# A change to a kernel

A Trainium2 kernel in raw Bass. Each change is traced through the code before it is run; then its result is given, and at the end why.

## The inputs

From the reference program:

~~~python
kernel_name = 'mk_xattn_ffn_d4_seqx_r8_367e93'
~~~

The reference program's inputs, by name, type and shape:

~~~text
x: float32 [4, 512, 128]
ctx_1024: float32 [4, 77, 128]
mask_BxS2_bf1: bool [4, 77]
mask_Bx1xSxS2_fk1: float32 [4, 1, 512, 77]
mask_BxS2_bk0: bool [4, 77]
L0_xattn_Wq: float32 [128, 128]
L0_xattn_bq: float32 [128]
L0_xattn_Wk: float32 [128, 128]
L0_xattn_bk: float32 [128]
L0_xattn_Wv: float32 [128, 128]
L0_xattn_bv: float32 [128]
L0_xattn_Wo: float32 [128, 128]
L0_xattn_bo: float32 [128]
L0_ffn_Wg: float32 [128, 8]
L0_ffn_gamma: float32 [8, 128]
L0_ffn_beta: float32 [8, 128]
L0_ffn_W1: float32 [8, 128, 512]
L0_ffn_b1: float32 [8, 512]
L0_ffn_W2: float32 [8, 512, 128]
L0_ffn_b2: float32 [8, 128]
L1_xattn_ln_x_g: float32 [128]
L1_xattn_ln_x_b: float32 [128]
L1_xattn_ln_l_g: float32 [128]
L1_xattn_ln_l_b: float32 [128]
L1_xattn_qn_g: float32 [64]
L1_xattn_kn_g: float32 [64]
L1_xattn_Wq: float32 [128, 1024]
L1_xattn_Wkv: float32 [128, 2048]
L1_xattn_Wout: float32 [1024, 128]
L1_xattn_bout: float32 [128]
L1_ffn_router_w: float32 [8, 128]
L1_ffn_actor_w1: float32 [50, 128]
L1_ffn_actor_b1: float32 [50]
L1_ffn_actor_w2: float32 [6, 50]
L1_ffn_actor_b2: float32 [6]
L1_ffn_gate_w: float32 [8, 336, 128]
L1_ffn_up_w: float32 [8, 336, 128]
L1_ffn_down_w: float32 [8, 128, 336]
L2_xattn_wq: float32 [128, 128]
L2_xattn_bq: float32 [128]
L2_xattn_wk: float32 [128, 128]
L2_xattn_bk: float32 [128]
L2_xattn_wv: float32 [128, 128]
L2_xattn_bv: float32 [128]
L2_xattn_wo: float32 [128, 128]
L2_xattn_bo: float32 [128]
L2_ffn_P_w: float32 [64, 128]
L2_ffn_U1: float32 [12, 64]
L2_ffn_U2: float32 [12, 64]
L2_ffn_U3: float32 [12, 64]
L2_ffn_W1: float32 [12, 512, 128]
L2_ffn_W2: float32 [12, 128, 512]
L2_ffn_b2: float32 [12, 128]
L3_xattn_ln_gamma: float32 [128]
L3_xattn_ln_beta: float32 [128]
L3_xattn_Wq: float32 [128, 512]
L3_xattn_Wkv: float32 [128, 1024]
L3_xattn_Wout: float32 [512, 128]
L3_ffn_router_w: float32 [128, 8]
L3_ffn_router_b: float32 [8]
L3_ffn_sw1: float32 [128, 256]
L3_ffn_sb1: float32 [256]
L3_ffn_sw2: float32 [256, 128]
L3_ffn_sb2: float32 [128]
L3_ffn_rw1: float32 [8, 128, 256]
L3_ffn_rb1: float32 [8, 256]
L3_ffn_rw2: float32 [8, 256, 128]
L3_ffn_rb2: float32 [8, 128]
~~~

## The kernel

This version passes the check below. Parts that the changes do not touch are left out, as marked.

~~~python
import math
from collections import namedtuple
from contextlib import ExitStack
import concourse.bass as bass
from concourse import mybir
F32 = mybir.dt.float32
F32R = mybir.dt.float32r
U8 = mybir.dt.uint8
U32 = mybir.dt.uint32
ALU = mybir.AluOpType
ACT = mybir.ActivationFunctionType
AX = mybir.AxisListType
P = 128
BATCH, SEQ, KEYS = 4, 512, 77
TILES = BATCH * SEQ // P
# ... lines 16 to 24 left out
class Core:
    def __init__(self, nc, ctx, dram, layers):
        self.nc, self.ctx, self.dram, self.layers = nc, ctx, dram, layers
        self.ps = ctx.enter_context(nc.psum_tensor("banks", [P, 8, 512], F32))
# ... lines 29 to 45 left out
    def sb(self, ctx, name, shape, dt=F32):
        return ctx.enter_context(self.nc.sbuf_tensor(f"sb_{name}", shape, dt))
# ... lines 48 to 80 left out
def constants(c, norm, fetch):
# ... lines 82 to 84 left out
    early = c.ctx.enter_context(ExitStack())
    made = LatentContext(c, early)
# ... lines 87 to 136 left out
    return made, early
# ... lines 138 to 157 left out
class Norm:
    def __init__(self, c, tag, turn, early=3, inner_eps=None, gain=None, shift=None, split=False):
        self.early = early
        self.c, self.split, self.inner_eps, self.gain, self.shift = c, split, inner_eps, gain, shift
# ... lines 162 to 209 left out
    def turn(self, pe, b, bank):
        pe.wait_ge(self.staged, b + 1)
        for t in range(TPB):
            ins = pe.transpose(self.c.ps[:, bank, t * P:(t + 1) * P], self.stage[:, b % HALVES, t, :], self.c.ident[:])
        ins.then_inc(self.turned, 1)
# ... lines 215 to 227 left out
    def wait(self, eng, b=BATCH - 1):
# ... lines 229 to 234 left out
def cross_attention(c, norm, fetch, nxt, tag, H, D, score_scale, mask):
    nc, ps = c.nc, c.ps
    FB = H * D // P
    HB = H // FB
    GROUP = 4
    COLS = P // GROUP if FB == 1 else D
    GROUPS = H // GROUP
    PROBS = TPB
    biased = split = FB == 1
    on_pe = split and mask == "scaled"
    def masked_on_pe(n):
        return on_pe and n < TILES and n % 2 == 1
    with ExitStack() as ctx:
# ... lines 248 to 250 left out
        kdiag = c.sb(ctx, f"{tag}_kdiag", [P, BATCH, FB, HB, KEYS], F32R if split else F32)
        if split:
# ... lines 253 to 281 left out
        PV, Y, Q = (6, 7, (6, 6)) if split else (5, 6, (7, 4))
        if split:
# ... lines 284 to 291 left out
        AHEAD, SCORES_AT = 3, GROUPS - 2 if split else GROUPS
        def later(n, k):
            return 0 <= n + k < TILES
        with nc.Block() as block:
# ... lines 296 to 301 left out
            def _(pool):
# ... lines 303 to 330 left out
                if split:
                    low_keys(0)
                if split:
# ... lines 334 to 336 left out
                if split:
# ... lines 338 to 340 left out
                for n in range(TILES):
                    if split and n % TPB == 2 and n // TPB + 1 < BATCH:
# ... lines 343 to 346 left out
                    if split and n in (3, 6):
                        low_keys(n // 3 + 1)
                    if biased and n == 4:
                        norm.wait(pool)
                        add_bias(HALVES)
            @block.tensor
            def _(pe):
                fetch.wait(pe, "w")
                for j in range(FB):
                    pe.matmul(ps[:, K_AT[j], 0:BATCH * KEYS], wk[:, j * P:(j + 1) * P], c.ctxT[:].rearrange("p b k -> p (b k)"),
                              start=True, stop=True).then_inc(k_done, 1)
                for b in range(BATCH):
                    if FB > 1:
                        pe.wait_ge(kT_ready, b + 1)
                    at = ps[0:KEYS, V_AT, b * P:(b + 1) * P] if FB == 1 else ps[0:KEYS, V_AT[b], :]
                    pe.matmul(at, c.ctxT[:, b, :], wv[:], start=True, stop=True).then_inc(v_done, 1)
                def queries(b, j):
                    if j >= 2:
                        pe.wait_ge(q_ready, b * FB + j - 1)
                    pe.matmul(ps[:, Q[j % 2], :], wq[:, j * P:(j + 1) * P], c.normT[:, b * SEQ:(b + 1) * SEQ], start=True, stop=True).then_inc(q_done, 1)
                def wait_scores_read(n):
                    if mask is None or masked_on_pe(n):
                        pe.wait_ge(shifted, n + 1)
                    else:
                        pe.wait_ge(masked, masks_added(n) + 1)
                def scores(n):
                    b, i = n // TPB, n % TPB
                    if i == 0 and split:
                        pe.wait_ge(kdiag_low_ready, b + 1)
                        pe.wait_ge(q_low_ready, b + 1)
                    elif i == 0:
                        pe.wait_ge(q_ready, b * FB + FB)
                    if i == 0:
                        pe.wait_ge(kdiag_ready, (b + 1) * FB)
                    if n > 0:
                        wait_scores_read(n - 1)
                    t = i * P
                    keys = kdiag[:, b:b + 1]
                    if split:
                        high, low = (x[:, b:b + 1].rearrange("p b j (g h) k -> p (b j g) (h k)", g=BANKS) for x in (kdiag, kdiag_low))
                        for g in range(BANKS):
                            last = split_product(pe, ps[:, g, 0:H // BANKS * KEYS], (q_high[:, b % HALVES, t:t + P], q_low[:, b % HALVES, t:t + P]),
                                                 (high[:, g], low[:, g]), stop=not masked_on_pe(n))
                        if masked_on_pe(n):
                            if n == 1:
                                pe.wait_ge(eye_ready, 1)
                            pe.wait_ge(mask_parted, n // 2 + 1)
                            for x in (mask_high, mask_low):
                                for g in range(BANKS):
                                    last = pe.matmul(ps[:, g, 0:H // BANKS * KEYS], eye[:], x[:, n // 2, :], start=False, stop=x is mask_low)
                    else:
                        for j in range(FB):
                            last = pe.matmul(ps[:, j // 2, j % 2 * HB * KEYS:(j % 2 + 1) * HB * KEYS], qT[:, b % HALVES, j, t:t + P],
                                             keys[:, :, j].rearrange("p b h k -> p (b h k)"), start=True, stop=True)
                    last.then_inc(scored, 1)
                def turn(n, g):
                    pe.wait_ge(normed, n * 2 + g * 2 // GROUPS + 1)
                    if g >= 2:
                        pe.wait_ge(turn_read, n * GROUPS + g - 1)
                    for a in range(GROUP):
                        h = g * GROUP + a
                        last = pe.transpose(ps[0:KEYS, TURN + g % 2, a * P:(a + 1) * P], prob[:, n % PROBS, h * KEYS:(h + 1) * KEYS], c.ident[:])
                    last.then_inc(turned, 1)
                def product(n, g):
                    if n == 0 and g == 0 and biased:
                        pe.wait_ge(v_ready, GROUP)
                    pe.wait_ge(turn_read, n * GROUPS + g + 1)
                    for a in range(GROUP):
                        h = g * GROUP + a
                        if FB == 1:
                            last = pe.matmul(ps[a * COLS:(a + 1) * COLS, PV, 0:P], v_all[:, n // TPB, h, :], probT[:, h, :], start=(g == 0), stop=(g == GROUPS - 1))
                        else:
                            last = pe.matmul(ps[h % 2 * D:(h % 2 + 1) * D, PV, h // 2 * P:(h // 2 + 1) * P], v_all[:, n // TPB, h, :], probT[:, h, :], start=True, stop=True)
                    if g == GROUPS - 1:
                        last.then_inc(pv_done, 1)
                def output(n):
                    pe.wait_ge(mixed_ready, n + 1)
                    pe.wait_ge(y_added, n + 1)
                    for j in range(FB):
                        last = pe.matmul(ps[:, Y, 0:P], mixedT[:, j * P:(j + 1) * P], wo[:, j, :], start=(j == 0), stop=(j == FB - 1))
                    last.then_inc(y_done, 1)
                def tile(n):
                    project = list(range(FB)) if n % TPB == 0 and later(n, TPB) else []
                    def next_queries():
                        if project:
                            queries(n // TPB + 1, project.pop(0))
                    next_queries()
                    turn(n, 0)
# ... lines 435 to 450 stand in the diff
                for j in range(FB):
                    queries(0, j)
                if split:
                    keep_busy(pe, c, TURN, 10)
                for n in range(AHEAD):
                    scores(n)
                    if n == 0 and split:
                        keep_busy(pe, c, TURN, 10)
                    if n == 1:
                        norm.turn(pe, 2, TURN)
                        norm.turn(pe, 3, TURN + 1)
                        if split:
                            keep_busy(pe, c, PV, 12)
                norm.wait(pe)
                for n in range(TILES):
# ... lines 466 to 471 stand in the diff
                if biased:
                    act.wait_ge(k_done, 1)
                    act.activation(kT[:, 0, :], ps[:, K_AT[0], 0:BATCH * KEYS], ACT.Identity, bias=c.vec(f"{tag}_bk")).then_inc(kT_ready, 1)
                    act.wait_ge(kT_ready, 1)
                    act.activation(kT_high[:], kT[:], ACT.Copy).then_inc(k_high_ready, 1)
                    if on_pe:
                        fetch.wait(act, "mask")
                        act.activation(mask_raw[:], masks, ACT.Copy, scale=-1e9).then_inc(mask_scaled, 1)
                else:
                    for j in range(FB):
                        act.wait_ge(k_done, j + 1)
                        act.activation(kT[:, j, :], ps[:, K_AT[j], 0:BATCH * KEYS], ACT.Copy).then_inc(kT_ready, 1)
                    for b in range(BATCH):
                        act.wait_ge(v_done, b + 1)
                        act.activation(v_all[:, b].rearrange("k h v -> k (h v)"), ps[0:KEYS, V_AT[b], :], ACT.Copy).then_inc(v_ready, 1)
                norm.roots(act, norm.early, BATCH)
                def queries(b, j):
                    act.wait_ge(q_done, b * FB + j + 1)
                    if biased:
                        act.activation(qT[:, b % HALVES, j, :], ps[:, Q[j % 2], :], ACT.Identity, bias=bq[:], scale=score_scale).then_inc(q_ready, 1)
                    else:
                        act.activation(qT[:, b % HALVES, j, :], ps[:, Q[j % 2], :], ACT.Copy, scale=score_scale).then_inc(q_ready, 1)
                def high_queries(b):
                    act.wait_ge(q_ready, b + 1)
                    act.activation(q_high[:, b % HALVES], qT[:, b % HALVES, 0, :], ACT.Copy).then_inc(q_high_ready, 1)
                def exps(n):
                    act.wait_ge(shifted, n + 1)
                    act.activation(prob[:, n % PROBS, :], prob[:, n % PROBS, :], ACT.Exp).then_inc(exped, 1)
                def group_turned(n, g):
                    act.wait_ge(turned, n * GROUPS + g + 1)
                    act.activation(probT[:, g * GROUP:(g + 1) * GROUP, :].rearrange("k h t -> k (h t)"), ps[0:KEYS, TURN + g % 2, :], ACT.Copy).then_inc(turn_read, 1)
                def mixed(n):
                    act.wait_ge(pv_done, n + 1)
                    act.activation(mixedT[:], ps[:, PV, 0:FB * P], ACT.Copy).then_inc(mixed_ready, 1)
                def tile(n):
                    project = list(range(FB)) if n % TPB == 0 and later(n, TPB) else []
                    for g in range(GROUPS):
                        if project:
                            queries(n // TPB + 1, project.pop(0))
                        if g == SCORES_AT and later(n, 2):
                            exps(n + 2)
                        group_turned(n, g)
                    for j in project:
                        queries(n // TPB + 1, j)
                    mixed(n)
                    if SCORES_AT == GROUPS and later(n, 2):
                        exps(n + 2)
                    if split and n % TPB == 0 and later(n, TPB):
                        high_queries(n // TPB + 1)
                if biased:
                    act.wait_ge(prepared, 1)
                for j in range(FB):
                    queries(0, j)
                if split:
                    high_queries(0)
                if on_pe:
                    act.wait_ge(mask_scaled, 1)
                    act.activation(mask_high[:].rearrange("p n (h k) -> p n h k", k=KEYS), bcast(mask_raw[:, 1:TILES:2], [None, TPB, None]),
                                   ACT.Copy).then_inc(mask_high_ready, 1)
                exps(0)
                norm.take(act, 2, TURN)
                norm.take(act, 3, TURN + 1)
                exps(1)
                for n in range(TILES):
                    tile(n)
                    if n == TILES - 2:
                        nxt.norm.roots(act, 0, 3)
                nxt.norm.take(act, 0, 0)
                nxt.norm.take(act, 1, 1)
            @block.vector
            def _(dve):
                if biased:
                    dve.tensor_scalar(bq[:], c.vec(f"{tag}_bq"), score_scale, None, ALU.mult).then_inc(prepared, 1)
                def spread_keys(b):
                    member = c.head16[:].rearrange("p (a g) -> p g a", g=GROUP) if FB == 1 else c.pairsum[:, 0:P:D].unsqueeze(1)
                    for j in range(FB):
                        dve.wait_ge(k_high_ready if split else kT_ready, j + 1)
                        dve.tensor_tensor(kdiag[:, b, j].rearrange("p (g a) k -> p g a k", g=member.shape[1]),
                                          bcast((kT_high if split else kT)[:, j, b * KEYS:(b + 1) * KEYS], list(member.shape[1:]) + [None]),
                                          bcast(member, [None, None, KEYS]), ALU.mult).then_inc(kdiag_ready, 1)
                norm.moments(dve, norm.early, BATCH)
                if split:
# ... lines 554 to 556 left out
                norm.scales(dve, norm.early, BATCH)
# ... lines 558 to 814 left out
def dense_experts(c, norm, fetch, nxt, tag, router_kind, kind, R, F, lag):
# ... lines 816 to 818 left out
    GROUP = 1 if gated else 2
# ... lines 820 to 824 left out
    with ExitStack() as ctx:
# ... lines 826 to 850 left out
        with nc.Block() as block:
# ... lines 852 to 1010 left out
            def _(act):
# ... lines 1012 to 1040 left out
                norm.roots(act, norm.early, BATCH)
# ... lines 1042 to 1059 left out
            def _(dve):
# ... lines 1061 to 1124 left out
                norm.moments(dve, norm.early, BATCH)
                if folded:
                    shifted(0)
                norm.scales(dve, norm.early, BATCH)
# ... lines 1129 to 1231 left out
def latent_attention(c, norm, fetch, nxt, made):
# ... lines 1233 to 1240 left out
    for turn in range(TURNS + 1):
# ... lines 1242 to 1248 left out
    with ExitStack() as ctx:
# ... lines 1250 to 1294 left out
        with nc.Block() as block:
# ... lines 1296 to 1352 left out
            def _(pe):
                def project(out, p, kind, tokens):
# ... lines 1355 to 1363 left out
                def use_side(kind, of):
# ... lines 1365 to 1369 left out
                    if kind == KL:
# ... lines 1371 to 1374 left out
                        last = project(out, p, 1, norm.parts(b * SEQ, (b + 1) * SEQ))
                    elif kind == Q:
                        last = project(out, p, 0, norm.parts(b * SEQ, (b + 1) * SEQ))
# ... lines 1378 to 1400 left out
                    elif kind == KC:
                        pe.wait_ge(w_parted, of + 1)
                        last = project(out[:, 0:BATCH * KEYS], of, 1, (made.cT_high[:], made.cT_low[:]))
# ... lines 1404 to 1455 left out
                def product(turn, k):
                    p, b = turn // BATCH, turn % BATCH
                    pe.wait_ge(exped, turn * CHUNKS + k + 1)
                    if k == 0 and turn > 0:
                        pe.wait_ge(mixed_ready, turn)
                    for h in range(2):
                        if k < TPB:
                            last = pe.matmul(O[HEAD[h]], v[:, turn % 2, k, HEAD[h]], probT[:, k, h, :], start=(k == 0), stop=False)
                        else:
                            last = pe.matmul(O[HEAD[h]], vc[:, p % 2, b, HEAD[h]], probT[0:KEYS, k, h, :], start=False, stop=True)
                    last.then_inc(pv_done, 1)
# ... lines 1467 to 1507 left out
                for turn in range(TURNS):
# ... lines 1509 to 1515 left out
                    if turn > 0:
                        product(turn - 1, 2)
# ... lines 1518 to 1522 left out
                    if turn > 0:
                        product(turn - 1, 3)
# ... lines 1525 to 1529 left out
                    if turn > 0:
                        use_side(SUM, turn - 1)
                        product(turn - 1, 4)
# ... lines 1533 to 1539 left out
                    product(turn, 0)
# ... lines 1541 to 1545 left out
                    product(turn, 1)
# ... lines 1547 to 1550 left out
                for k in (2, 3, 4):
                    product(TURNS - 1, k)
# ... lines 1553 to 1557 left out
            def _(act):
                norm.roots(act, norm.early, BATCH)
# ... lines 1560 to 1661 left out
            def _(dve):
# ... lines 1663 to 1712 left out
                norm.moments(dve, norm.early, BATCH)
# ... lines 1714 to 1718 left out
                norm.scales(dve, norm.early, BATCH)
# ... lines 1720 to 1782 left out
def mixture_addressed(c, norm, fetch, nxt):
    nc, ps, tag = c.nc, c.ps, "L2f"
    L, HID, ADDR, K = 12, 512, 64, 3
    FB = HID // P
# ... lines 1787 to 1789 left out
    with ExitStack() as ctx:
# ... lines 1791 to 1819 left out
        with nc.Block() as block:
# ... lines 1821 to 1886 left out
                def turn(n):
                    pe.wait_ge(gelu_ready, n + 1)
                    if n >= 2:
                        pe.wait_ge(turn_read, n - 1)
                    for f in range(FB):
                        last = pe.transpose(ps[:, TURN + n % 2, f * P:(f + 1) * P], hid[:, n, f * P:(f + 1) * P], c.ident[:])
                    last.then_inc(turned, 1)
# ... lines 1894 to 1938 left out
            def _(act):
                norm.roots(act, norm.early, BATCH)
# ... lines 1941 to 1967 left out
            def _(dve):
                step = InOrder(dve, order)
                norm.moments(dve, norm.early, BATCH)
                norm.part(dve, 0)
                norm.scales(dve, norm.early, BATCH)
# ... lines 1973 to 2070 left out
def program(nc, dram, out, layers=(0, 8)):
    with ExitStack() as ctx:
# ... lines 2073 to 2094 left out
        norms = [
            Norm(c, "L0", 0),
            Norm(c, "L0f", 1, inner_eps=1e-6, split=True),
            Norm(c, "L1", 2, early=2, inner_eps=1e-5, gain=c.vec("L1_lg"), shift=c.vec("L1_lb"), split=True),
            Norm(c, "L1f", 3, early=2, split=True),
            Norm(c, "L2", 4, early=2),
            Norm(c, "L2f", 5, split=True),
            Norm(c, "L3", 6, inner_eps=1e-5, gain=c.vec("L3_g"), shift=c.vec("L3_b")),
            Norm(c, "L3f", 7, split=True),
        ]
        made, early = constants(c, norms[layers[0]], fetches[layers[0]])
# ... lines 2106 to 2115 left out
        for i in range(layers[0], layers[1]):
            if i > 2:
                early.close()
# ... lines 2119 to 2145 left out
    both = lambda n: np.concatenate([a[f"L3_ffn_s{n}"][None], a[f"L3_ffn_r{n}"]])
# ... lines 2147 to 2184 left out
~~~

## The check

Each version is built for the chip and then run in the instruction-level simulator with its race detector on. The run must end, and the outputs must be finite and agree with the reference within bounds. A version can fail by a data race, a semaphore race, a deadlock, NaN or inf, wrong values, a read of memory that it has not written, or a refusal by the build. The simulator fills memory that was never written with NaN and refuses most reads of bytes that still belong to an earlier tile. The race detector takes semaphore waits and drains, with what follows from them, as order. Queue order serves between TensorE's matmuls and transposes, except in the row-tile case below; on another engine it does not order a compute instruction's write after an earlier compute instruction's read, whatever the distance. It also counts as data races, when nothing orders them, two engines on one PSUM bank and 32-partition quadrant, reads included; two matmuls from different row tiles of one tiling mode into one bank and quadrant; and two Pool instructions in which different Q7 cores both read or both write the same 16 partitions, the cores being counted from each operand's start partition. A wait on an engine's compute instruction covers its earlier compute instructions. Most reads of SBUF or PSUM bytes last written under another tensor's name are refused, padding included.

## Change 1, to the kernel above

~~~diff
--- before.py
+++ after.py
@@ -435,16 +435,19 @@
                     next_queries()
                     turn(n, 1)
                     next_queries()
-                    for g in range(GROUPS):
-                        if g > 0 and g + 1 < GROUPS:
+                    if n > 0:
+                        output(n - 1)
+                    for g in range(0, GROUPS, 2):
+                        if g > 0:
+                            turn(n, g)
                             turn(n, g + 1)
                         if g == SCORES_AT and later(n, AHEAD):
                             scores(n + AHEAD)
-                        product(n, g)
-                        next_queries()
+                        for x in range(g, g + 2):
+                            product(n, x)
+                            next_queries()
                     if SCORES_AT == GROUPS and later(n, AHEAD):
                         scores(n + AHEAD)
-                    output(n)
                 if not biased:
                     pe.wait_ge(v_ready, BATCH)
                 norm.wait(pe, 0)
@@ -466,6 +469,7 @@
                     tile(n)
                 wait_scores_read(TILES - 1)
                 nxt.norm.turn(pe, 0, 0)
+                output(TILES - 1)
                 nxt.norm.turn(pe, 1, 1)
             @block.scalar
             def _(act):
~~~

### Trace

1. The hunks, in order.
   - Hunk 1a, PE `tile(n)`: `output(n - 1)` is inserted after `turn(n, 1)` and the third `next_queries()`. It touches bank Y, `mixedT`, and semaphores `mixed_ready`, `y_added`, `y_done`.
   - Hunk 1b: the group loop steps by 2. For g > 0, `turn(n, g)` and `turn(n, g + 1)` come together (banks TURN and TURN+1, `turn_read`, `turned`).
   - Hunk 1c: products run in pairs, each followed by `next_queries()` (bank PV, banks Q, `pv_done`, `q_done`).
   - Hunk 1d: the closing `output(n)` of the tile is removed.
   - Hunk 2: `output(TILES - 1)` is placed between `nxt.norm.turn(pe, 0, 0)` and `nxt.norm.turn(pe, 1, 1)`.

2. Constants. SEQ = 512, BATCH = 4 and P = 128 give TILES = 16. `TPB` is not printed, but four 128-token tiles per batch is what `t * P` over a 512-wide bank implies, so TPB = 4. With FB == 1, `PV, Y, Q = (6, 7, (6, 6))` and GROUP = 4. The name `head16` and its split by GROUP point to H = 16, so GROUPS = 4 and SCORES_AT = 2. With FB > 1, PV = 5, Y = 6, Q = (7, 4), and `SCORES_AT == GROUPS`.

3. Turn order, FB == 1, tile n. Before: t0, t1, p0, t2, p1, t3, scores, p2, p3. After: t0, t1, output(n-1), p0, p1, t2, t3, scores, p2, p3. Does t3 overwrite a TURN bank that is still unread? Turn g = 2 waits `turn_read` >= 4n+1, the reader of group 0. Turn g = 3 waits 4n+2, the reader of group 1. The next tile's t0 and t1 have no such wait, but p2 and p3 of tile n waited for 4n+3 and 4n+4. This closes on `pe.wait_ge(turn_read, n * GROUPS + g + 1)`.

4. Could pairing the turns stop Act? Act in tile n does groups 0 and 1, then `exps(n + 2)`, then groups 2 and 3. `exps(n + 2)` needs `shifted` n+3, which comes from scores(n+2), issued in PE tile n-1 or in the prologue. Scores(n+3) waits for the read of scores(n+2), not for an Act group of this tile. No cycle appears in the printed PE and Act lines.

5. FB > 1 with GROUPS = 2 (H = 8, D = 64): the loop has only g = 0 and does p0 and p1, then scores. The `next_queries()` calls number three before the loop and two inside it, five for FB = 4, so all projections are issued. Queries j >= 2 wait `q_ready` b*4+j-1, which Act produces. Act issues queries 0 before group 0 and queries 1 before group 1, and the rest after group 1. PE queries(b, 2) is the third call, before p0, and needs `q_ready` b*4+1, which is Act's query 0, so it is met. Queries(b, 3) needs b*4+2, and Act reaches query 1 after group 0. This closes.

6. `probT` is one buffer, and Act writes its group g in tile n+1 after `turned`. In the old order, t0(n+1) came after p3(n), and it still does. Act's wait on `turned` covers PE's earlier instructions. This closes.

7. Is `mixedT` overwritten before output(n-1) has read it? Act's mixed(n) waits `pv_done` n+1, raised by product(n, GROUPS-1), which comes after output(n-1) on PE. The Trainium skill's TensorE page says matmuls complete in program order. This closes.

8. PV bank against the next tile's products. Product(n, 0) overwrites PV, and Act's mixed(n-1) must have read it. Output(n-1) holds `pe.wait_ge(mixed_ready, n + 1)`, that is, mixed_ready >= n, and stands before product(n, 0). The products are safe.

9. Who else writes bank PV? For FB == 1, queries write `ps[:, Q[j % 2], :]` with Q = (6, 6), the same bank as PV = 6. Queries are issued by the first `next_queries()` of tile n whenever n % 4 == 0 and later(n, 4) holds: n = 0, 4, 8. The question is whether mixed(n-1) has finished reading bank 6 by then.
   - Before, tile 3 ended with output(3), whose wait was mixed_ready >= 4, and only then did tile 4 begin with queries(2, 0). That wait ordered Act's read ahead of the matmul.
   - After, tile 3 ends with product(3, 3), which increments `pv_done` to 4, then a `next_queries()` with an empty list. Tile 4 starts with project = [0] and `next_queries()` calls queries(2, 0). As j = 0, the branch `if j >= 2` is not taken, so no wait is met. The matmul writes 512 columns of bank 6 with start=True.
   - Act's mixed(3) does `act.wait_ge(pv_done, 4)` and then reads `ps[:, PV, 0:FB * P]`, which is bank 6, columns 0:128. It can start only once product(3, 3) has completed, which is directly in front of queries(2, 0) on PE.

10. Does anything earlier on PE imply mixed(3) is complete? The last waits are turn_read >= 16 (group 3 of tile 3) and those before it. Act issues mixed(3) after that group's copy, so they do not cover it. The moved output(3), with mixed_ready >= 4, comes two turns after the queries. Nothing orders the two accesses. It is a TensorE write against a ScalarE read in one bank and all quadrants, on the same bytes. The PSUM page of the Trainium skill calls this pair a collision even at different addresses. The same happens at n = 8 with mixed(7). At n = 0 there is no prior mixed.

11. FB > 1: Q is banks 7 and 4, PV is 5, Y is 6, so early queries do not touch PV or Y. The fault belongs to the FB == 1 path.

12. Could a deadlock come first? Turn(n+1, 0) now precedes output(n) and needs `normed` 2(n+1)+1. If DVE waits for y_done n+1 before the work that norming tile n+1 needs, PE and DVE would lock. The DVE tile order and the place of `y_added` are left out, so this cannot be decided. The tail is similar: `nxt.norm.turn(pe, 0, 0)` needs staged >= 1 for the next norm, whose batch 0 concerns tiles 0 to 3. Output(15) then runs, and whether staging waits on y 15 lies in unseen lines.

13. Weighing. The certain fault in the printed lines is the unordered bank-6 pair, queries(2, 0) against mixed(3), because the wait in `output` moved behind the first `next_queries()`. Overwritten values would follow from it, but the race is met first. A deadlock at tile 1 would precede it, but only with an unseen DVE order. The forecast is a data race in PSUM bank 6.

Verdict before the run: it fails with a data race (chance of passing: 5 in 100).

### Result

The version failed with a data race.

~~~text
PsumBankConflict: PSUM bank conflict (core 0): Activation READ(banks) and the earlier PE WRITE(banks) both use PSUM bank 6, partitions 0-31, and nothing orders them: the earlier instruction is PE instruction #275 and engine Activation is only synchronized with PE instructions through #274.
Prior Instruction I-632 :  PE Matmult out=[dt.float32@banks_set+3072:[[4096, 128], [1, 512]]] in=[dt.float32@sb_normT_set+1024:[[2048, 128], [1, 512]], dt.float32@sb_fetched0_set+256:[[2300, 128], [1, 128]]] start_tensor_calc=True stop_tensor_calc=True tile_size=(128, 128) tile_position=(0, 0)  update:S[L0_q_done]++1
Current Instruction I-1383 : ACT Activation wait:S[L0_pv_done]>=4 out=[dt.float32@sb_L0_mixedT_set:[[128, 128], [1, 128]]] in=[dt.float32@banks_set+3072:[[4096, 128], [1, 128]], 0, 1, 0] func=ActivationFunctionType.Copy  update:S[L0_mixed_ready]++1
~~~

## Trying a fix

Steps 9 and 10 found this fault: PE #275, writing 512 columns of bank 6, is `queries(2, 0)`, and Act's read under `L0_pv_done` >= 4 is `mixed(3)`, covered through #274 only. A `mixed_ready` wait before the split path's projection supplies the order at tiles 4 and 8.

~~~diff
--- before.py
+++ after.py
@@ -431,4 +431,6 @@
                         if project:
                             queries(n // TPB + 1, project.pop(0))
+                    if split and project and n > 0:
+                        pe.wait_ge(mixed_ready, n)
                     next_queries()
                     turn(n, 0)
~~~

The wait places `mixed(n - 1)` before the query matmul. Act needs only `pv_done` >= n for it, and PE has already issued that product, so no cycle arises. In the other direction `product(n, 0)` waits for Act's group 0 copy, which follows its query read. Left-out DVE lines still decide the tail, where `nxt.norm.turn(pe, 0, 0)` precedes `output(TILES - 1)`; a deadlock there is the main remaining risk. Chance of passing: 82 in 100.

The patched version passed the check.

The run confirms that `pe.wait_ge(mixed_ready, n)` ahead of the first `next_queries()` cures the fault, and that neither the moved outputs nor the tail blocks in the simulator; the patched version was not run on a chip. PE now waits for Act's read before the queries at tiles 4 and 8, as the original did, so `turn(n, 0)` stands behind that wait in those two tiles. Calling `output(n - 1)` at that place in those two tiles would also supply the order, but would take back more of the change.

## Why change 1 failed

The deciding rule is the check's, and the PSUM page of the Trainium skill supports it: two engines on one bank and quadrant need ordering. Before the change, `output(3)` and `output(7)` ended their tiles, and the `pe.wait_ge(mixed_ready, n + 1)` in them held PE until Act's read was done. That page reports a hardware error and wrong read data when such accesses coincide, and the write also replaces the bytes `mixed(3)` needs, so the result on a chip could be wrong.

The trace in hindsight. Steps 9 and 10 decided it, and both hold. Step 2 inferred TPB = 4 and H = 16 from unprinted definitions; the wait for 4 at this read fits TPB = 4, while H is not confirmed by the message. Step 12 left open a deadlock from `turn(n + 1, 0)` preceding `output(n)`, and one at the tail. The patched version keeps both orders, the first in every tile after tile 0, so neither blocks in the simulator.

To carry over. When a call that contains a wait is moved later on an engine's queue, check every instruction that it moves past, here the next tile's `queries` into a bank that `PV` and `Q` share. Where such an instruction relied on the wait, something else must order it with the other engine's access.
